# A change to a kernel

A Trainium2 kernel in raw Bass. Each change is traced through the code before it is run; then its result is given, and at the end why.

## The inputs

From the reference program:

~~~python
kernel_name = 'mk_early_fusion_d1_tok_img1024_r4_4831ce'
~~~

The reference program's inputs, by name, type and shape:

~~~text
x: float32 [16, 3, 96, 96]
txt: float32 [16, 32, 256]
L0_tok_cls_token: float32 [1, 1, 256]
L0_tok_cls_pos_embedding: float32 [1, 1, 256]
L0_tok_ln1_g: float32 [768]
L0_tok_ln1_b: float32 [768]
L0_tok_W: float32 [768, 256]
L0_tok_bias: float32 [256]
L0_tok_ln2_g: float32 [256]
L0_tok_ln2_b: float32 [256]
L0_attn_wq: float32 [256, 256]
L0_attn_wk: float32 [256, 256]
L0_attn_wv: float32 [256, 256]
L0_ffn_shared_up: float32 [1, 256, 1024]
L0_ffn_shared_down: float32 [1, 1024, 256]
L0_ffn_routed_up: float32 [8, 256, 1024]
L0_ffn_routed_down: float32 [8, 1024, 256]
L0_ffn_router_w: float32 [256, 8]
~~~

## The kernel

This version passes the check below. Parts that the changes do not touch are left out, as marked.

~~~python
from contextlib import ExitStack
import concourse.bass as bass
from concourse import mybir
F32 = mybir.dt.float32
F32R = mybir.dt.float32r
I32 = mybir.dt.int32
U32 = mybir.dt.uint32
ALU = mybir.AluOpType
ACT = mybir.ActivationFunctionType
AX = mybir.AxisListType
P = 128
NB, NPATCH, NTXT, D, F, NE = 16, 36, 32, 256, 1024, 8
# ... lines 13 to 15 left out
EPS = 1e-5
KD = D // P
KF = F // P
TOK, NTOK = 96, 6
SHORT = NB * NPATCH % P
TROWS = [SHORT] + [P] * (NB * NPATCH // P)
NPT = len(TROWS)
FIRST = [sum(TROWS[:i]) for i in range(NPT)]
AROWS = [SHORT + 1] + TROWS[1:]
KP = PATCH // P
GB = 4
NG = NB // GB
GT = GB * SEQ
QSCALE = 1.0 / 16.0
NT = -(-T // P)
TPAD = NT * P
ROWS = [min(P, T - P * i) for i in range(NT)]
LAG = 3
SG = 3
NSG = NT // SG
SN = SG * P
# ... lines 37 to 43 stand in the diff
GROUPS_OF = [-(-min(SN * (q + 1), T) // GT) for q in range(NSG)]
FREE_ROWS = 13
EMPTY_AT = 4
S_VALID, S_RANK, S_THR, S_TILE = 0, NT, NT + NE, NT + NE + CAP
S_TOK = S_TILE + TILES
S_SPARE = S_TOK + NT
S_ONE = S_SPARE + 1
NSMALL = S_ONE + NE
def fusion_layer(nc, patches, txt, cls_token, cls_pos, ln1_gb, tok_w, tok_bias, ln2_g, ln2_b,
                 wq, wk, wv, w_up, w_dn, router_w, c_mats, c_small, c_pe, c_rope, out):
    ctx = ExitStack()
    early = ExitStack()
    shared = ExitStack()
    def sb(name, shape, dt=F32, where=ctx, side="left"):
        return where.enter_context(nc.sbuf_tensor(name, shape, dt, side=side))
    def sem(name):
        return ctx.enter_context(nc.semaphore(name))
    xn_d = nc.dram_tensor("normalized_tokens", [T + P, D], F32).ap()
    base_d = nc.dram_tensor("residual_tokens", [T, D], F32).ap()
    with ctx:
        mats = sb("mats", [P, 3, P])
# ... lines 65 to 68 left out
        stage = sb("stage", [P, 2, UPW])
# ... lines 70 to 74 left out
        eplace = sb("eplace", [1, TILES], I32)
        ekeep = sb("ekeep", [1, 2, TILES])
        ytab = sb("ytab", [1, 2, TILES])
        additions = sb("additions", [1, TILES], I32)
        tend_int = sb("tend_int", [1, NE], I32)
        rw = sb("rw", [P, KD, NE])
        rws = sb("rws", [P, 2, KD, NE], F32R)
        st2 = sb("st2", [SEQ, NG, GB, 6])
        mv2 = sb("mv2", [SEQ, NG, GB, 2])
        rs2 = sb("rs2", [SEQ, NG, GB])
        nb2 = sb("nb2", [SEQ, NG, GB])
        sp2 = sb("sp2", [SEQ, NG, GB])
        token = sb("token", [P, NT])
        slot = sb("slot", [P, 2 * NT])
        lane = sb("lane", [P, 2 * NT])
        mark = sb("mark", [P, 2 * NT])
        turn_count = sb("turn_count", [P, 2 * NT])
        lanes = sb("lanes", [P, P])
        tile_from = sb("tile_from", [P, TILES])
        gate = sb("gate", [P, TILES])
        dest = sb("dest", [P, TILES], I32)
# ... lines 96 to 101 stand in the diff
        before_y = ExitStack()
        hn2 = sb("hn2", [SEQ, 2, GB, D], where=before_y)
        rout = sb("rout", [P, 8, NT * NE], where=before_y)
        rpick = sb("rpick", [P, 2, NT * NE], where=before_y)
        rsel = sb("rsel", [P, (NT + 1) * NE], where=before_y)
        rcmp = sb("rcmp", [P, NE * CAP], where=before_y)
        zero = sb("zero", [P, D], where=before_y)
        sb("gap2", [P, 152], where=before_y)
        base = sb("base", [P, NT, D], where=before_y)
        before_y.close()
        xy_all = sb("xy_all", [P, TILES, D])
        ring0 = early.enter_context(nc.sbuf_tensor("ring0", [P, 2 * EW], F32))
        n = KP * D
        tw = ring0[:, 0:n].rearrange("p (k d) -> p k d", k=KP)
        pe = ring0[:, n:n + NPT * D].rearrange("p (i d) -> p i d", i=NPT)
        n += NPT * D
        wqk = ring0[:, n:n + 2 * KD * D].rearrange("p (w k d) -> p w k d", w=2, k=KD)
        n += 2 * KD * D
        wvs = ring0[:, n:n + KD * D].rearrange("p (k d) -> p k d", k=KD)
        slots12 = ExitStack()
        xp = sb("xp", [P, NPT, PATCH], where=slots12)
# ... lines 123 to 136 left out
        tn = sb("tn", [P, NPT, D], where=slots12)
        xtxt = sb("xtxt", [P, NG, D], where=slots12)
        h = sb("h", [SEQ, NB, D], where=slots12)
        vv = sb("vv", [SEQ, 2, GB, D], where=slots12)
        slots12.close()
        sb("slots12", [P, 4 * EW], where=early)
        turned = ExitStack()
        lturn = sb("lturn", [NE, TPAD], where=turned)
        turned.close()
        in_lane = sb("in_lane", [P, 2 * NT, P], where=early)
        above = sb("above", [P, 2 * NT, TILES], where=early)
        in_tile = sb("in_tile", [P, 2 * NT, TILES], where=early)
        told = sb("told", [P, 2 * NT, 2, TILES], where=early)
        tok = ExitStack()
        xT = sb("xT", [P, 2, KP, P], where=tok)
        tt = sb("tt", [P, NPT, D], where=tok)
        vecs = sb("vecs", [P, 2, D], where=tok)
        biasr = sb("biasr", [1, D], where=tok)
        tst = sb("tst", [P, 2 * NPT, 12], where=tok)
        tmv = sb("tmv", [P, 2 * NPT, 2], where=tok)
# ... lines 157 to 163 stand in the diff
        shared.close()
        hgT = sb("hgT", [P, 2, 2, KF, P], F32R, side="right")
        ps = ctx.enter_context(nc.psum_tensor("ps", [P, 8, 512], F32))
        patches_in = [sem(f"patches_in{i}") for i in range(NPT)]
        tok_w_in, tok_vec_in, consts_in = sem("tok_w_in"), sem("tok_vec_in"), sem("consts_in")
        attn_w_in, cls_in, router_in = sem("attn_w_in"), sem("cls_in"), sem("router_in")
        s_dve = sem("dve_chain")
        s_pool = sem("pool_chain")
        half_ready = sem("half_ready")
        t_stats, t_rstd, t_shift = sem("t_stats"), sem("t_rstd"), sem("t_shift")
        t_normed, t_tr, t_aff, t_gain = sem("t_normed"), sem("t_tr"), sem("t_aff"), sem("t_gain")
        t_mm, t_stats2, t_rstd2, t_done = sem("t_mm"), sem("t_stats2"), sem("t_rstd2"), sem("t_done")
        bias_in, pe_ready, ones_ready = sem("bias_in"), sem("pe_ready"), sem("ones_ready")
        first_in = sem("first_in")
        pe_in, rope_in, text_in = [sem(f"pe_in{i}") for i in range(NPT)], sem("rope_in"), sem("text_in")
        rows_of_text_in = sem("rows_of_text_in")
        x_stats, x_rstd, x_normed = sem("text_stats"), sem("text_rstd"), sem("text_normed")
        img_in = [sem(f"img_in{i}") for i in range(NPT)]
        a_stats, a_rstd, a_normed, a_tr, a_hT = (sem(n) for n in ("a_stats", "a_rstd", "a_normed", "a_tr", "a_hT"))
        a_norm_in, a_low, a_whi, a_w = sem("a_norm_in"), sem("a_low"), sem("a_whi"), sem("a_w")
        a_qk, a_rope, a_v, a_vs = (sem(n) for n in ("a_qk", "a_rope", "a_v", "a_vs"))
        a_scores, a_sub, a_exp, a_pT, a_pTs = (sem(n) for n in ("a_scores", "a_sub", "a_exp", "a_pT", "a_pTs"))
        a_pv, a_h2 = sem("a_pv"), sem("a_h2")
        f_shift = sem("f_shift")
        f_stats, f_rstd, f_normed, f_base, f_tr, f_hi, f_lo = (
            sem(n) for n in ("f_stats", "f_rstd", "f_normed", "f_base", "f_tr", "f_hi", "f_lo"))
        pads, rws_ready, logits = sem("pads"), sem("rws_ready"), sem("logits")
        l_turned, l_taken = sem("l_turned"), sem("l_taken")
        r_sub, r_exp, r_mask, r_prefix, r_tiles = (
            sem(n) for n in ("r_sub", "r_exp", "r_mask", "r_prefix", "r_tiles"))
        r_told, r_table_mm, r_table = sem("r_told"), sem("r_table_mm"), sem("r_table")
        xn_out = [sem(f"xn_out{i}") for i in range(2)]
        base_kept, base_in = sem("base_kept"), [sem(f"base_in{q}") for q in range(NSG)]
        trash_in = sem("trash_in")
        rows_in = [sem(f"rows_in{i}") for i in range(4)]
        p_high = sem("p_high")
# ... lines 200 to 206 stand in the diff
        e_up, e_act, e_tr, e_hi, e_lo = (sem(n) for n in ("e_up", "e_act", "e_tr", "e_hi", "e_lo"))
        ffn_done, y_ready, y_out = sem("ffn_done"), sem("y_ready"), sem("y_out")
        r_additions = sem("r_additions")
        base_out, rows_free = sem("base_out"), sem("rows_free")
        def parts_of(i):
            p, parts = FIRST[i], []
            while p < FIRST[i] + TROWS[i]:
                n = min(NPATCH - p % NPATCH, FIRST[i] + TROWS[i] - p)
                parts.append((p // NPATCH, p % NPATCH, p - FIRST[i], n))
                p += n
            return parts
        def runs_of(i):
            runs = []
            for b, first, row, n in parts_of(i):
                if runs and n == NPATCH and runs[-1][4] == NPATCH:
                    runs[-1][1] += 1
                else:
                    runs.append([b, 1, first, row, n])
            return runs
        LAST_TILE = [max(i for i in range(NPT) if FIRST[i] < GB * NPATCH * (g + 1)) for g in range(NG)]
# ... lines 227 to 245 left out
        LANES, TABLE, TABLE_AT = 128, 256, 15
# ... lines 247 to 259 left out
        def _(sp):
# ... lines 261 to 301 left out
            def load_base(q):
                i0, i1 = SG * q, min(SG * (q + 1), T // P)
# ... lines 304 to 323 left out
            sp.dma_start(base[0:ROWS[NT - 1], NT - 1, :], base_d[P * (NT - 1):T, :]).then_inc(base_in[NSG - 1], 16)
            def store_base(q):
                i0, i1 = SG * q, min(SG * (q + 1), T // P)
                sp.wait_ge(s_base, SG * (q + 1))
                sp.dma_start(out[P * i0:P * i1, :].rearrange("(i p) d -> p i d", p=P), base[:, i0:i1, :]).then_inc(base_out, 16)
            def place_rows(t):
                sp.wait_ge(rows_in[t % 4], 16 * (t // 4 + 1))
                if t >= 2:
                    sp.wait_ge(x_tr, t - 1)
                sp.dma_start(xg[:, t % 2, :], xy_all[:, t, :]).then_inc(x_in[t % 2], 16)
            store_base(0)
            place_rows(0)
            place_rows(1)
            store_base(1)
            store_base(2)
            sp.dma_start(out[P * (NT - 1):T, :], base[0:ROWS[NT - 1], NT - 1, :]).then_inc(base_out, 16)
            for t in range(2, TILES):
                place_rows(t)
            sp.wait_ge(y_out, 16 * TILES)
        @block.gpsimd
        def _(pool):
            link_count = [0]
            def link(ins):
# ... lines 347 to 356 stand in the diff
            def split(x, part, c0, c1):
                pool.wait_ge(w_in[part], 16 * (x + 1))
                hi, lo = (ring[:, x % RING, v, UPW * part + c0:UPW * part + c1] for v in range(2))
# ... lines 360 to 372 stand in the diff
                    return
                last.then_inc(w_free, 1)
                if part == 1:
                    turn_done(x)
                load_weights(2 * x + part + 2)
            link(nc.gpsimd.memset(half_neg[:, :], -0.5))
            pool.sem_inc(half_ready, 1)
            pool.dma_start(tt[SHORT:SHORT + 1, 0, :], cls_token).then_inc(cls_in, 16)
            pool.dma_start(pe[SHORT:SHORT + 1, 0, :], cls_pos).then_inc(cls_in, 16)
            nc.gpsimd.memset(trs[:, :], 1.0).then_inc(ones_ready, 1)
            nc.gpsimd.memset(hT_n[:, :, :, T:TPAD].bitcast(F32), 0.0).then_inc(pads, 1)
            def root(o, i, n, done):
                nc.gpsimd.tensor_tensor(o, i, half_neg[0:n, 0:o.shape[-1]], ALU.pow).then_inc(done, 1)
            def attention_root(i):
                pool.wait_ge(a_stats, i + 1)
                r = AROWS[i]
                root(ars[0:r, i:i + 1], amv[0:r, i, 1:2], r, a_rstd)
            def text_norm():
                pool.wait_ge(x_stats, 1)
                root(xrs[:, :], xmv[:, :, 1], P, x_rstd)
                pool.wait_ge(x_rstd, 1)
                for j in range(NG):
                    nc.gpsimd.tensor_scalar(xtxt[:, j, :], xtxt[:, j, :], xmv[:, j, 0:1], xrs[:, j:j + 1], ALU.subtract,
# ... lines 396 to 417 left out
            PIECE = UPW // 4
            def piece(x, n):
                part, k = n // 4, n % 4
                last = split(x, part, PIECE * k, PIECE * (k + 1))
                if k == 3:
                    last.then_inc(w_free, 1)
                    if part == 1:
                        turn_done(x)
                    load_weights(2 * x + part + 2)
# ... lines 427 to 436 left out
            load_weights(0)
# ... lines 438 to 444 left out
            load_weights(1)
# ... lines 446 to 467 left out
            piece(1, 0)
            piece(1, 1)
            flat_root(2)
            piece(1, 2)
            piece(1, 3)
            flat_root(3)
            for n in range(4, 8):
                piece(1, n)
            def gather_rows(t0, t1):
                for t in range(t0, t1):
                    if t >= 4:
                        pool.wait_ge(rows_in[t % 4], 16 * (t // 4))
                    pool.indirect_dma_start(
                        xy_all[:, t, :], None, xn_d,
                        bass.IndirectOffsetOnAxis(ap=dest[:, t:t + 1].bitcast(U32), axis=0)).then_inc(rows_in[t % 4], 16)
            def add_rows(t0, t1):
                for t in range(t0, t1):
                    if t >= 1:
                        pool.wait_ge(y_out, pool.value_load(additions[0:1, t:t + 1], min_val=16, max_val=16 * TILES))
                        pool.sem_inc(rows_free, 1)
# ... lines 488 to 505 stand in the diff
            prepare_half(4, 0)
            gather_rows(15, 17)
            prepare_half(4, 1)
            gather_rows(17, 19)
            add_rows(0, 1)
            prepare_half(5, 0)
            gather_rows(19, 21)
            add_rows(1, 2)
            prepare_half(5, 1)
            gather_rows(21, 23)
            add_rows(2, 3)
            prepare_half(6, 0)
            gather_rows(23, 25)
            prepare_half(6, 1)
            add_rows(3, 4)
            prepare_half(7, 0)
            add_rows(4, 5)
            prepare_half(7, 1)
            add_rows(5, 6)
            prepare_half(8, 0, 0, UPW // 2)
            add_rows(6, 8)
            prepare_half(8, 0, UPW // 2, UPW)
            add_rows(8, 10)
            prepare_half(8, 1, 0, UPW // 2)
            add_rows(10, 11)
            prepare_half(8, 1, UPW // 2, UPW)
            add_rows(11, TILES)
        @block.scalar
        def _(act):
# ... lines 535 to 558 left out
            def attention_copy(k):
                act.wait_ge(a_tr, k + 1)
                for o, i in placings(k, 0):
                    last = nc.scalar.activation(o, i, ACT.Copy)
                last.then_inc(a_hT, 1)
            def attention_values(g):
# ... lines 565 to 567 left out
                nc.scalar.activation(vv[:, g % 2, :, :].rearrange("p (a b) d -> p a (b d)", a=2),
                                     ps[0:SEQ, 6:8, :], ACT.Copy).then_inc(a_vs, 1)
# ... lines 570 to 577 left out
            def attention_probs(g):
# ... lines 579 to 581 left out
                nc.scalar.activation(prT[:, :, :], ps[0:SEQ, 6, 0:GT].rearrange("p (b s) -> p b s", b=GB),
                                     ACT.Copy).then_inc(a_pTs, 1)
# ... lines 584 to 592 left out
            def flat_base(g):
                for b in range(GB):
                    last = nc.scalar.activation(h[:, GB * g + b, :], h[:, GB * g + b, :], ACT.Identity,
                                                bias=nb2[:, g, b:b + 1], scale=sp2[:, g, b:b + 1])
                last.then_inc(f_base, 1)
            def flat_high(g):
                act.wait_ge(f_tr, g + 1)
                for c in range(KD):
                    nc.scalar.activation(hT_n[:, 0, c, GT * g:GT * (g + 1)], flat_ps(g, c), ACT.Copy).then_inc(f_hi, 1)
# ... lines 602 to 624 left out
            attention_norm(4)
            attention_values(0)
            attention_copy(8)
            for g in range(NG):
                attention_exp(g)
                attention_probs(g)
                if g >= 1:
                    flat_norm(g - 1)
                if g + 1 < NG:
                    attention_values(g + 1)
                if 1 <= g < NG - 1:
                    flat_high(g - 1)
                    flat_base(g - 1)
            def shared_act(n0, n1):
                for n in range(n0, n1):
                    act.wait_ge(s_up, n + 1)
                    up = ps[:, up_bank[n % 2], 0:SN]
                    if n >= HB:
                        act.wait_ge(s_down, n - HB + 1)
                    nc.scalar.activation(hid[:, n % HB, 0, :], up, ACT.Gelu)
                    nc.scalar.activation(up, up, ACT.Gelu).then_inc(s_act, 1)
# ... lines 646 to 659 stand in the diff
            flat_base(2)
            shared_act(3, 4)
            flat_norm(3)
            shared_act(4, 5)
            logits_copy(0)
            flat_high(3)
# ... lines 666 to 680 stand in the diff
                    act.wait_ge(e_up, 2 * s + 2)
                nc.scalar.activation(xgT[:, c, 0, :, :], ps[:, 4, 0:KD * P].rearrange("p (k t) -> p k t", k=KD),
                                     ACT.Copy).then_inc(x_hi, 1)
            for s in (-2, -1):
                x_high(s, s % 2, first=True)
            def step(s, c, first=False, x=True, up=True, tr=True):
                if x:
                    x_high(s, c, first)
                if up:
                    if not (first and s < 1):
                        act.wait_ge(e_tr, 2 * s)
                    for half in range(2):
                        act.wait_ge(e_up, 2 * s + (3 + half))
                        nc.scalar.activation(hg[:, 1 - c, 512 * half:512 * (half + 1)], ps[:, hidden_bank + half, :],
                                             ACT.Gelu).then_inc(e_act, 1)
                if tr:
                    if not (first and s < 2):
                        act.wait_ge(ffn_done, s)
                    for half in range(2):
                        act.wait_ge(e_tr, 2 * s + (1 + half))
                        nc.scalar.activation(hgT[:, c, 0, 4 * half:4 * half + 4, :],
                                             ps[:, turned_bank + half, :].rearrange("p (k t) -> p k t", k=4),
                                             ACT.Copy).then_inc(e_hi, 1)
            run_steps(act, step)
        @block.tensor
        def _(te):
            def transpose(o, i, n):
                return nc.tensor.transpose(o, i, ident[0:n, 0:n])
            def ring_place(turn):
                return nc.s_assert_within(turn % 4, 0, RING - 1,
                                          skip_runtime_bounds_check_because="eplace is made of a place in the ring")
# ... lines 712 to 794 left out
            def flat_transposes(g):
# ... lines 796 to 799 left out
                elif g == 3:
# ... lines 801 to 819 left out
            def router(q):
# ... lines 821 to 825 left out
                split_product(ps[0:NE, 7, 0:SN],
                              [([rws[:, v, c, :] for v in range(2)],
                                [hT_n[:, v, c, SN * q:SN * (q + 1)] for v in range(2)])
                               for c in range(KD)]).then_inc(l_turned, 1)
            def router_turn():
                te.wait_ge(l_taken, NSG)
                for i in range(NT):
                    last = transpose(ps[:, 7, SN + NE * i:SN + NE * (i + 1)], lturn[:, P * i:P * (i + 1)], NE)
                last.then_inc(logits, 1)
            def shared_up(n0, n1):
                for n in range(n0, n1):
                    q, f = n // KF, n % KF
# ... lines 838 to 840 left out
                    split_product(ps[:, up_bank[n % 2], 0:SN],
                                  [([ring[:, 0, v, F * c + P * f:F * c + P * (f + 1)] for v in range(2)],
                                    [hT_n[:, v, c, SN * q:SN * (q + 1)] for v in range(2)]) for c in range(KD)]
                                  ).then_inc(s_up, 1)
            def shared_down(n0, n1):
                for n in range(n0, n1):
                    q, f = n // KF, n % KF
# ... lines 848 to 851 left out
                    elif f == 0:
                        te.wait_ge(s_base, SG * q)
                    for j in range(SG):
                        a = [hid[:, n % HB, v, P * j:P * (j + 1)] for v in range(2)]
                        b = [ring[:, 0, v, UPW + D * f:UPW + D * (f + 1)] for v in range(2)]
                        for m, (x, y) in enumerate(((0, 0), (0, 1), (1, 0))):
                            last = nc.tensor.matmul(ps[:, down_bank[j], 0:D], a[x], b[y], start=f == 0 and m == 0,
                                                    stop=f == KF - 1 and m == 2)
# ... lines 860 to 895 left out
            te.wait_ge(w_ready, 4)
# ... lines 897 to 919 left out
            shared_steps(10, TABLE_AT)
# ... lines 921 to 926 left out
            last.then_inc(r_table_mm, 1)
            shared_steps(TABLE_AT, NSG * KF)
            te.wait_ge(r_tiles, 1)
            first_turn = te.value_load(eplace[0:1, 0:1], min_val=4, max_val=4 * NX + RING)
            for n in range(NSG * KF - LAG, NSG * KF):
                shared_down(n, n + 1)
                if n + 1 < NSG * KF:
                    x_transposes(n + 1 - NSG * KF, (n + 1 - NSG * KF) % 2, first=True)
            te.wait_ge(s_down, NSG * KF)
            te.sem_inc(ffn_done, 1)
            def step(s, c, first=False, x=True, up=True, tr=True):
                if x:
                    x_transposes(s, c, first)
                if up:
# ... lines 941 to 943 left out
                    else:
                        turn = te.value_load(eplace[0:1, bass.ds(s + 1, 1)], min_val=4, max_val=4 * NX + RING)
                    te.wait_ge(w_ready, turn + 1)
                    place = ring_place(turn)
                    w = ring[:, bass.ds(place, 1), :, :].rearrange("p a v n -> p (a v) n")
# ... lines 949 to 966 left out
                if not (first and s < 1):
# ... lines 968 to 970 left out
                    turn = te.value_load(eplace[0:1, bass.ds(s - 1, 1)], min_val=4, max_val=4 * NX + RING)
                    place = ring_place(turn)
                    w = ring[:, bass.ds(place, 1), :, :].rearrange("p a v n -> p (a v) n")
                    split_product(ps[:, 5, 0:D],
                                  [([hgT[:, 1 - c, v, k, :] for v in range(2)],
                                    [w[:, v, UPW + D * k:UPW + D * (k + 1)] for v in range(2)])
                                   for k in range(KF)]).then_inc(ffn_done, 1)
            run_steps(te, step)
        @block.vector
        def _(dve):
# ... lines 981 to 999 left out
            def tok_stats2(i):
# ... lines 1001 to 1008 left out
                v.scalar_tensor_tensor(out=tt[0:r, i, :], in0=o, scalar=tmv[0:r, n, 0:1], in1=vecs[0:r, 0, :],
                                       op0=ALU.subtract, op1=ALU.mult).then_inc(t_gain, 1)
# ... lines 1011 to 1040 left out
            def attention_low(k):
                dve.wait_ge(a_hT, k + 1)
                for (o, i), (high, _) in zip(placings(k, 1), placings(k, 0)):
                    last = v.tensor_tensor(o, i, high.bitcast(F32), ALU.subtract)
                last.then_inc(a_low, 1)
            def attention_weights():
                dve.wait_ge(a_whi, 1)
                v.tensor_tensor(wqk2[:, 1, :, :, :], wqk[:, :, :, :], wqk2[:, 0, :, :, :].bitcast(F32), ALU.subtract)
                v.tensor_tensor(wv2[:, 1, :, :], wvs[:, :, :], wv2[:, 0, :, :].bitcast(F32),
                                ALU.subtract).then_inc(a_w, 1)
# ... lines 1051 to 1059 left out
            def attention_rope(g):
                v.tensor_tensor(qk[:, 0, :, :], qk[:, 0, :, :], ps[:, 4:6, 0:GT], ALU.add)
                v.tensor_tensor(qk[:, 1, :, :], qk[:, 1, :, :], ps[:, 2:4, 0:GT], ALU.subtract).then_inc(a_rope, 1)
# ... lines 1063 to 1095 left out
            def flat_low(g):
                cols = slice(GT * g, GT * (g + 1))
                for c in range(KD):
                    dve.wait_ge(f_hi, KD * g + c + 1)
                    last = v.tensor_tensor(hT_n[:, 1, c, cols], flat_ps(g, c), hT_n[:, 0, c, cols].bitcast(F32), ALU.subtract)
# ... lines 1101 to 1150 left out
            v.tensor_tensor(rws[:, 1, :, :], rw[:, :, :], rws[:, 0, :, :].bitcast(F32), ALU.subtract).then_inc(rws_ready, 1)
            def shared_parts(n0, n1):
                for n in range(n0, n1):
                    dve.wait_ge(s_act, n + 1)
                    v.tensor_tensor(hid[:, n % HB, 1, :], ps[:, up_bank[n % 2], 0:SN], hid[:, n % HB, 0, :].bitcast(F32),
                                    ALU.subtract).then_inc(s_lo, 1)
            def shared_end(i0, i1):
                for i in range(i0, i1):
                    dve.wait_ge(s_down, KF * (i // SG + 1))
                    dve.wait_ge(base_in[i // SG], 16 * (1 + i // SG // (NSG - 1)))
                    r = ROWS[i]
                    v.tensor_tensor(base[0:r, i, :], base[0:r, i, :], ps[0:r, down_bank[i % SG], 0:D], ALU.add).then_inc(s_base, 1)
            for g in range(NG):
                attention_softmax(g)
                if g >= 1:
                    flat_stats(g - 1)
                attention_sums(g)
                if g + 1 < NG:
                    attention_turn(g + 1)
                if g >= 1:
                    flat_shift(g - 1)
                if g + 1 < NG:
                    attention_rope(g + 1)
                if g == NG - 1:
                    shared_parts(0, 1)
                attention_end(g)
                if 1 <= g < NG - 1:
                    flat_low(g - 1)
            flat_stats(3)
            shared_parts(1, 2)
            flat_low(2)
            shared_parts(2, 3)
            flat_shift(3)
# ... lines 1184 to 1189 stand in the diff
            dve.wait_ge(logits, 1)
            lg = n3(ps[:, 7, SN:SN + NT * NE])
            link(v.tensor_reduce(rsm[:, 0, :], lg, AX.X, ALU.max))
            v.tensor_tensor(n3(rout[:, 0, :]), lg, over_e(rsm[:, 0, :]), ALU.subtract).then_inc(r_sub, 1)
            dve.wait_ge(r_exp, 1)
            link(v.tensor_reduce(rsm[:, 1, :], n3(rout[:, 1, :]), AX.X, ALU.add))
            link(v.reciprocal(rsm[:, 2, :], rsm[:, 1, :]))
            link(v.tensor_tensor(n3(rout[:, 2, :]), n3(rout[:, 1, :]), over_e(rsm[:, 2, :]), ALU.mult))
            shared_parts(6, 7)
            for k in range(2):
                pk, gk = rout[:, 2 + k, :], rsm[:, 3 + k, :]
                pick = rpick[:, k, :]
                link(v.tensor_reduce(gk, n3(pk), AX.X, ALU.max))
                link(v.tensor_tensor(n3(rout[:, 4, :]), n3(pk), over_e(gk), ALU.is_equal))
                link(v.tensor_tensor(n3(rout[:, 4, :]), n3(rout[:, 4, :]), rank, ALU.mult))
                link(v.tensor_reduce(rsm[:, 5 + k, :], n3(rout[:, 4, :]), AX.X, ALU.max))
                link(v.tensor_tensor(n3(pick), over_e(rsm[:, 5 + k, :]), rank, ALU.is_equal))
                if k == 0:
                    link(v.scalar_tensor_tensor(out=rout[:, 3, :], in0=pick, scalar=-2.0, in1=pk,
                                                op0=ALU.mult, op1=ALU.add))
                    shared_parts(7, 8)
            link(v.tensor_tensor(rsel[:, 0:NE * NT], rpick[:, 0, :], rpick[:, 1, :], ALU.add))
            v.memset(rsel[:, NE * NT:], 0.0)
            v.tensor_tensor(n3(rsel[:, 0:NE * NT]), n3(rsel[:, 0:NE * NT]),
                            over_e(small[:, S_VALID:S_VALID + NT]), ALU.mult).then_inc(r_mask, 1)
# ... lines 1215 to 1220 stand in the diff
            c3 = rcmp[:, :].rearrange("p (e k) -> p e k", k=CAP)
            link(v.tensor_tensor(c3, rtab[:, 0, :].unsqueeze(2).to_broadcast([P, NE, CAP]),
                                 small[:, S_THR:S_THR + CAP].unsqueeze(1).to_broadcast([P, NE, CAP]), ALU.is_gt))
            link(v.tensor_reduce(rtab[:, 1, :], c3, AX.X, ALU.add))
            link(v.tensor_tensor_scan(rtab[:, 2, :], small[:, S_ONE:S_ONE + NE], rtab[:, 1, :], 0.0, ALU.mult, ALU.add))
            link(v.tensor_scalar(unused[:, :], rtab[:, 2, NE - 1:NE], -1.0, float(TILES), ALU.mult, ALU.add))
            link(v.tensor_scalar(rtab[:, 2, EMPTY_AT:], rtab[:, 2, EMPTY_AT:], unused[:, :], None, ALU.add))
            link(v.tensor_tensor(rtab[:, 3, :], rtab[:, 2, :], rtab[:, 1, :], ALU.subtract))
            link(v.tensor_scalar(rtab[:, 3, :], rtab[:, 3, :], float(P), None, ALU.mult))
# ... lines 1230 to 1235 stand in the diff
            link(last)
            link(v.tensor_copy(tend_int[:, :], rtab[0:1, 2, :]))
            TO = 2 * NT
            link(v.tensor_tensor(above[:, :, :], slot[:, :].unsqueeze(2).to_broadcast([P, TO, TILES]),
                                 tile_from[:, :].unsqueeze(1).to_broadcast([P, TO, TILES]), ALU.is_ge))
            link(v.tensor_reduce(turn_count[:, :], above[:, :, :], AX.X, ALU.add))
# ... lines 1242 to 1247 stand in the diff
                                 token[:, :].unsqueeze(1).to_broadcast([P, 2, NT]),
                                 lane[:, :].rearrange("p (k n) -> p k n", k=2), ALU.subtract))
            v.tensor_tensor(told[:, :, 0, :], in_tile[:, :, :], mark[:, :].unsqueeze(2).to_broadcast([P, TO, TILES]), ALU.mult)
# ... lines 1251 to 1259 stand in the diff
            link(v.tensor_reduce(etab[:, :], e3, AX.X, ALU.add))
            link(v.tensor_scalar(etab[:, :], etab[:, :], float(NE - 1), None, ALU.min))
            link(v.tensor_scalar(ekeep[:, 0, :], etab[0:1, :], float(RING - 1), float(-RING), ALU.is_ge, ALU.mult))
            link(v.tensor_scalar(ekeep[:, 1, :], etab[0:1, :], float(2 * RING - 1), float(-RING), ALU.is_ge, ALU.mult))
            link(v.tensor_tensor(ekeep[:, 0, :], ekeep[:, 0, :], ekeep[:, 1, :], ALU.add))
            link(v.tensor_scalar(ekeep[:, 1, :], etab[0:1, :], 5.0, 5.0, ALU.mult, ALU.add))
            v.tensor_tensor(eplace[:, :], ekeep[:, 0, :], ekeep[:, 1, :], ALU.add).then_inc(r_tiles, 1)
            tile_no = small[0:1, S_TILE:S_TILE + TILES]
            link(v.tensor_tensor(e3[0:1], e3[0:1], rtab[0:1, 2, :].unsqueeze(1).to_broadcast([1, TILES, NE]), ALU.mult))
            link(v.tensor_reduce(ytab[:, 0, :], e3[0:1], AX.X, ALU.max))
            first = rtab[0:1, 2, EMPTY_AT - 1:EMPTY_AT]
            link(v.tensor_tensor(unused[0:1, :], unused[0:1, :], first, ALU.add))
            link(v.tensor_scalar(ytab[:, 1, :], tile_no, unused[0:1, :], None, ALU.min))
            link(v.scalar_tensor_tensor(out=ytab[:, 1, :], in0=tile_no, scalar=first, in1=ytab[:, 1, :],
                                        op0=ALU.is_ge, op1=ALU.mult))
            link(v.tensor_tensor(ytab[:, 0, :], ytab[:, 0, :], ytab[:, 1, :], ALU.max))
            v.tensor_scalar(additions[:, :], ytab[:, 0, :], 1.0, 16.0, ALU.max, ALU.mult).then_inc(r_additions, 1)
            dve.wait_ge(r_table_mm, 1)
# ... lines 1278 to 1308 stand in the diff
                if tr:
                    for half in range(2):
                        dve.wait_ge(e_hi, 2 * s + (1 + half))
                        v.tensor_tensor(hgT[:, c, 1, 4 * half:4 * half + 4, :],
                                        ps[:, turned_bank + half, :].rearrange("p (k t) -> p k t", k=4),
                                        hgT[:, c, 0, 4 * half:4 * half + 4, :].bitcast(F32),
                                        ALU.subtract).then_inc(e_lo, 1)
                if not (first and s < 1):
                    dve.wait_ge(ffn_done, s + 1)
                    v.tensor_scalar(xy_all[:, bass.ds(s - 1, 1), :].rearrange("p a d -> p (a d)"), ps[:, 5, 0:D],
                                    gate[:, bass.ds(s - 1, 1)], None, ALU.mult).then_inc(y_ready, 1)
            run_steps(dve, step)
def kernel(**inputs):
    import numpy as np
    import concourse.bacc as bacc
    from concourse.bass_utils import run_bass_kernel_spmd
    a = {k.removeprefix("L0_"): np.asarray(v) for k, v in inputs.items()}
    f32 = np.float32
    side, ps = 6, 16
    patches = a["x"].reshape(NB, 3, side, ps, side, ps).transpose(0, 2, 4, 3, 5, 1).reshape(NB * NPATCH, PATCH)
# ... lines 1329 to 1346 left out
    arrays = {
# ... lines 1348 to 1351 left out
        "w_up": up.reshape(NX, KD, P, F).transpose(0, 2, 1, 3).reshape(NX, P, UPW),
        "w_dn": down.reshape(NX, KF, P, D).transpose(0, 2, 1, 3).reshape(NX, P, UPW),
# ... lines 1354 to 1364 left out
~~~

## The check

Each version is built for the chip and then run in the instruction-level simulator with its race detector on. The run must end, and the outputs must be finite and agree with the reference within bounds. A version can fail by a data race, a semaphore race, a deadlock, NaN or inf, wrong values, a read of memory that it has not written, or a refusal by the build. The simulator fills memory that was never written with NaN and refuses most reads of bytes that still belong to an earlier tile. The race detector takes semaphore waits and drains, with what follows from them, as order. Queue order serves between TensorE's matmuls and transposes, except in the row-tile case below; on another engine it does not order a compute instruction's write after an earlier compute instruction's read, whatever the distance. It also counts as data races, when nothing orders them, two engines on one PSUM bank and 32-partition quadrant, reads included; two matmuls from different row tiles of one tiling mode into one bank and quadrant; and two Pool instructions in which different Q7 cores both read or both write the same 16 partitions, the cores being counted from each operand's start partition. A wait on an engine's compute instruction covers its earlier compute instructions. Most reads of SBUF or PSUM bytes last written under another tensor's name are refused, padding included.

## Change 1, to the kernel above

~~~diff
--- before.py
+++ after.py
@@ -37,7 +37,7 @@
 TILES = (2 * T - 1) // P + NE
 CAP = -(-T // P)
 RING = 4
-HB = 5
+HB = 4
 EW = 2 * KD * F
 UPW = KD * F
 NX = NE + 1
@@ -96,6 +96,9 @@
         turning = ExitStack()
         qk = sb("qk", [P, 2, 2, GT], where=turning)
         turning.close()
+        sharing = ExitStack()
+        hid = sb("hid", [P, HB, 2, SN], F32R, where=sharing)
+        sharing.close()
         xgT = sb("xgT", [P, 2, 2, KD, P], F32R)
         hg = sb("hg", [P, 2, F])
         xg = sb("xg", [P, 2, D])
@@ -157,7 +160,6 @@
         trs = sb("trs", [P, 2 * NPT], where=tok)
         tnb = sb("tnb", [P, NPT], where=tok)
         tok.close()
-        hid = sb("hid", [P, HB, 2, SN], F32R, where=early)
         early.close()
         ring = sb("ring", [P, RING, 2, EW], F32R)
         hT_n = sb("hT_n", [P, 2, KD, TPAD], F32R, shared, "right")
@@ -200,7 +202,7 @@
         slot_free = sem("slot_free")
         empty_row = sem("empty_row")
         w_in = [sem(f"w_in{i}") for i in range(2)]
-        w_free, w_ready = sem("w_free"), sem("w_ready")
+        w_free, w_free_low, w_ready = sem("w_free"), sem("w_free_low"), sem("w_ready")
         s_up, s_act, s_lo, s_down, s_base = (sem(n) for n in ("s_up", "s_act", "s_lo", "s_down", "s_base"))
         x_in = [sem(f"x_in{i}") for i in range(2)]
         x_tr, x_hi, x_lo = sem("x_tr"), sem("x_hi"), sem("x_lo")
@@ -347,10 +349,15 @@
                 link_count[0] += 1
                 ins.then_inc(s_pool, 1)
                 pool.wait_ge(s_pool, link_count[0])
+            def half_split(m):
+                if m // 2 in (2, 3):
+                    pool.wait_ge(w_free_low, m - 3)
+                else:
+                    pool.wait_ge(w_free, m + 1 if m < 4 else m - 3)
             def load_weights(n):
                 if n < 2 * NX:
                     if n >= 2:
-                        pool.wait_ge(w_free, n - 1)
+                        half_split(n - 2)
                     pool.dma_start(stage[:, n % 2, :], (w_up, w_dn)[n % 2][n // 2, :, :]).then_inc(w_in[n % 2], 16)
             def tiles_before(x):
                 return pool.value_load(tend_int[0:1, x - 1:x], min_val=0, max_val=TILES)
@@ -360,13 +367,13 @@
                 link(nc.gpsimd.tensor_scalar(hi, stage[:, part, c0:c1], 1.0, 0.0, ALU.mult, ALU.add))
                 return nc.gpsimd.tensor_tensor(lo, stage[:, part, c0:c1], hi.bitcast(F32), ALU.subtract)
             def turn_done(x):
-                pool.wait_ge(w_free, 2 * x + 2)
+                half_split(2 * x + 1)
                 pool.sem_inc(w_ready, 4)
             def prepare_half(x, part, c0=0, c1=UPW):
                 if x > RING and part == 0 and c0 == 0:
                     pool.wait_ge(ffn_done, tiles_before(x - RING) + 1)
                     pool.sem_inc(slot_free, 1)
-                elif x in (RING - 1, RING) and part == 0:
+                elif x == RING and part == 0:
                     pool.wait_ge(ffn_done, 1)
                 last = split(x, part, c0, c1)
                 if c1 < UPW:
@@ -488,18 +495,18 @@
                     pool.wait_ge(y_ready, t + 1)
                     pool.indirect_dma_start(out, bass.IndirectOffsetOnAxis(ap=dest[:, t:t + 1].bitcast(U32), axis=0),
                                             xy_all[:, t, :], None, compute_op=ALU.add).then_inc(y_out, 16)
+            load_weights(6)
             pool.wait_ge(r_table, 1)
             pool.wait_ge(trash_in, 32)
             for n in range(2):
                 pool.wait_ge(xn_out[n], 16 * (NG // 2))
-            gather_rows(0, 6)
-            load_weights(6)
-            gather_rows(6, 10)
+            gather_rows(0, 4)
             load_weights(7)
             turn_done(2)
-            gather_rows(10, FREE_ROWS)
-            prepare_half(3, 0)
-            prepare_half(3, 1)
+            gather_rows(4, FREE_ROWS)
+            load_weights(8)
+            load_weights(9)
+            turn_done(3)
             pool.wait_ge(base_out, 16 * (NSG + 1))
             pool.wait_ge(r_additions, 1)
             gather_rows(13, 15)
@@ -646,14 +653,16 @@
             def logits_copy(q):
                 act.wait_ge(l_turned, q + 1)
                 nc.scalar.activation(lturn[:, SN * q:SN * (q + 1)], ps[0:NE, 7, 0:SN], ACT.Copy).then_inc(l_taken, 1)
-            def expert_high(n):
+            def expert_high(x, n):
                 part, k = n // 4, n % 4
                 if k == 0:
-                    act.wait_ge(w_in[part], 16 * 3)
-                if n == 0:
+                    act.wait_ge(w_in[part], 16 * (x + 1))
+                if n == 0 and x == 2:
                     act.wait_ge(base_kept, 16 * NG)
+                elif n == 0:
+                    act.wait_ge(r_table_mm, 1)
                 c = slice(UPW * part + 512 * k, UPW * part + 512 * (k + 1))
-                nc.scalar.activation(ring[:, 2, 0, c], stage[:, part, 512 * k:512 * (k + 1)], ACT.Copy).then_inc(p_high, 1)
+                nc.scalar.activation(ring[:, x, 0, c], stage[:, part, 512 * k:512 * (k + 1)], ACT.Copy).then_inc(p_high, 1)
             shared_act(0, 2)
             flat_high(2)
             shared_act(2, 3)
@@ -666,15 +675,14 @@
             shared_act(5, 6)
             logits_copy(1)
             logits_copy(2)
+            flat_base(3)
             act.wait_ge(r_sub, 1)
             nc.scalar.activation(rout[:, 1, :], rout[:, 0, :], ACT.Exp).then_inc(r_exp, 1)
             shared_act(6, 8)
-            flat_base(3)
-            shared_act(8, 11)
-            for n in range(8):
-                shared_act(11 + n, 12 + n)
-                expert_high(n)
-            shared_act(19, NSG * KF)
+            for x in (2, 3):
+                for n in range(8):
+                    shared_act(8 * (x - 1) + n, 8 * (x - 1) + n + 1)
+                    expert_high(x, n)
             def x_high(s, c, first=False):
                 act.wait_ge(x_tr, s + 3)
                 if not (first and s < 0):
@@ -1184,6 +1192,14 @@
             shared_parts(3, 5)
             flat_low(3)
             shared_parts(5, 6)
+            def expert_low(x, n):
+                part, k = n // 4, n % 4
+                dve.wait_ge(p_high, 8 * (x - 2) + n + 1)
+                c = slice(UPW * part + 512 * k, UPW * part + 512 * (k + 1))
+                last = v.tensor_tensor(ring[:, x, 1, c], stage[:, part, 512 * k:512 * (k + 1)],
+                                       ring[:, x, 0, c].bitcast(F32), ALU.subtract)
+                if k == 3:
+                    last.then_inc(w_free_low, 1)
             n3 = lambda a: a.rearrange("p (n e) -> p n e", e=NE)
             over_e = lambda a: a.unsqueeze(2).to_broadcast([P, NT, NE])
             rank = small[:, S_RANK:S_RANK + NE].unsqueeze(1).to_broadcast([P, NT, NE])
@@ -1215,6 +1231,7 @@
             shared_parts(8, 9)
             shared_end(0, SG)
             shared_parts(9, 10)
+            expert_low(2, 0)
             dve.wait_ge(r_prefix, 1)
             link(v.tensor_copy(rtab[:, 0, :], ps[:, 6, NE * NT:NE * (NT + 1)]))
             v.tensor_scalar(lanes[:, :], ps[:, 6, LANES:LANES + P], -float(P), None, ALU.add)
@@ -1230,6 +1247,7 @@
             link(v.tensor_tensor(n3(rout[:, 5, :]), n3(ps[:, 6, 0:NE * NT]),
                                  rtab[:, 3, :].unsqueeze(1).to_broadcast([P, NT, NE]), ALU.add))
             shared_parts(10, 11)
+            expert_low(2, 1)
             for k in range(2):
                 link(v.tensor_tensor(rout[:, 6 + k, :], rout[:, 5, :], rpick[:, k, :], ALU.mult))
                 last = v.tensor_reduce(slot[:, NT * k:NT * (k + 1)], n3(rout[:, 6 + k, :]), AX.X, ALU.add)
@@ -1242,6 +1260,7 @@
             link(v.scalar_tensor_tensor(out=lane[:, :], in0=turn_count[:, :], scalar=-float(P), in1=slot[:, :],
                                         op0=ALU.mult, op1=ALU.add))
             shared_parts(11, 12)
+            expert_low(2, 2)
             v.tensor_copy(in_tile[:, :, TILES - 1:], above[:, :, TILES - 1:])
             v.tensor_tensor(in_tile[:, :, 0:TILES - 1], above[:, :, 0:TILES - 1], above[:, :, 1:TILES], ALU.subtract)
             link(v.tensor_tensor(mark[:, :].rearrange("p (k n) -> p k n", k=2),
@@ -1251,9 +1270,13 @@
             v.tensor_tensor(told[:, :, 1, :], in_tile[:, :, :],
                             rsm[:, 3:5, :].rearrange("p k n -> p (k n)").unsqueeze(2).to_broadcast([P, TO, TILES]), ALU.mult)
             shared_parts(12, 13)
+            expert_low(2, 3)
             v.tensor_tensor(in_lane[:, :, :], lanes[:, :].unsqueeze(1).to_broadcast([P, TO, P]),
                             lane[:, :].unsqueeze(2).to_broadcast([P, TO, P]), ALU.is_equal).then_inc(r_told, 1)
-            shared_parts(13, TABLE_AT)
+            shared_parts(13, 14)
+            expert_low(2, 4)
+            shared_parts(14, TABLE_AT)
+            expert_low(2, 5)
             e3 = ecmp[:, :].rearrange("p (t e) -> p t e", e=NE)
             link(v.tensor_tensor(e3, small[:, S_TILE:S_TILE + TILES].unsqueeze(2).to_broadcast([P, TILES, NE]),
                                  rtab[:, 2, :].unsqueeze(1).to_broadcast([P, TILES, NE]), ALU.is_ge))
@@ -1278,31 +1301,25 @@
             v.tensor_copy(gate[:, :], ps[:, 6, TABLE + TILES:TABLE + 2 * TILES])
             v.tensor_scalar(dest[:, :], ps[:, 6, TABLE:TABLE + TILES], small[:, S_SPARE:S_SPARE + 1], None,
                             ALU.add).then_inc(r_table, 1)
-            def expert_low(n):
-                part, k = n // 4, n % 4
-                dve.wait_ge(p_high, n + 1)
-                c = slice(UPW * part + 512 * k, UPW * part + 512 * (k + 1))
-                last = v.tensor_tensor(ring[:, 2, 1, c], stage[:, part, 512 * k:512 * (k + 1)],
-                                       ring[:, 2, 0, c].bitcast(F32), ALU.subtract)
-                if k == 3:
-                    last.then_inc(w_free, 1)
             shared_parts(TABLE_AT, TABLE_AT + 1)
-            for n in range(8):
-                expert_low(n)
-                if n < 2:
-                    shared_parts(TABLE_AT + 1 + n, TABLE_AT + 2 + n)
-                elif n == 2:
-                    shared_end(SG, 2 * SG)
-                else:
-                    shared_parts(TABLE_AT + n, TABLE_AT + 1 + n)
+            expert_low(2, 6)
+            expert_low(2, 7)
+            shared_parts(TABLE_AT + 1, TABLE_AT + 3)
+            expert_low(3, 0)
+            shared_parts(TABLE_AT + 3, TABLE_AT + 4)
+            shared_end(SG, 2 * SG)
+            for n in range(1, 6):
+                expert_low(3, n)
+                shared_parts(TABLE_AT + 3 + n, TABLE_AT + 4 + n)
             def x_low(s, c, first=False):
                 dve.wait_ge(x_hi, s + 3)
                 v.tensor_tensor(xgT[:, c, 1, :, :], ps[:, 4, 0:KD * P].rearrange("p (k t) -> p k t", k=KD),
                                 xgT[:, c, 0, :, :].bitcast(F32), ALU.subtract).then_inc(x_lo, 1)
-            shared_parts(3 * KF - 1, 3 * KF)
             for s in (-2, -1):
                 x_low(s, s % 2, first=True)
             shared_end(2 * SG, NT)
+            expert_low(3, 6)
+            expert_low(3, 7)
             def step(s, c, first=False, x=True, up=True, tr=True):
                 if x:
                     x_low(s, c, first)
~~~

### Trace

1. The hunks, in order.
- `HB` 5 to 4: slots of `hid`, the `s_down` wait of `shared_act`.
- `hid` moves before `xgT`, in a stack closed at once.
- The old `hid` in `early` goes.
- New semaphore `w_free_low`.
- `half_split(m)` replaces the `w_free` wait of `load_weights`.
- `turn_done` uses `half_split(2x+1)`; the `ffn_done` ≥ 1 wait of `prepare_half` holds for x = 4 only.
- Pool order: `load_weights(6)` earlier, `prepare_half(3, ·)` replaced by loads 8, 9 and `turn_done(3)`.
- `expert_high(x, n)` writes `ring[:, x, 0]`; x = 3 waits on `r_table_mm`.
- ScalarE order: `flat_base(3)` earlier, experts 2 and 3 interleaved with `shared_act(8..23)`.
- `expert_low(x, n)` increments `w_free_low`; its calls are spread through VectorE's routing code, (3,6) and (3,7) after `x_low`.

2. Constants. `shared_act(8*(x-1)+n, ...)` ends at 23 = `NSG*KF - 1`, so NSG = 3 and NT = 9. `gather_rows(23, 25)` gives TILES = 25. UPW = 2048, SN = 384.

3. Where does `hid` lie? `sharing.close()` frees it, so the next allocations start at its base. `hid` is 4·2·384·4 = 12288 bytes. `xgT` is 2·2·2·128·4 = 4096 bytes, `hg` is 2·1024·4 = 8192 bytes. `hid` covers exactly `xgT` and `hg`, and stops short of `xg`. `qk` starts at the same base: 4·GT·4 bytes; with NT = 9, T ≤ 1152, GT ≤ 288, at most 4608 bytes. One slot is 3072 bytes: slot 0 is bytes 0–3071, slot 1 is 3072–6143, with high half 3072–4607 and low half 4608–6143.

4. Does `hid` overwrite `qk` while attention uses it? `shared_act(0, 2)` writes slot 0 and the high half of slot 1 after `act.wait_ge(s_up, n+1)`. On ScalarE it follows `attention_exp(3)` and `attention_probs(3)`. `s_up` comes from TensorE matmuls; the TensorE order against the score matmuls of group 3 is left out. The waits inside `attention_exp` are also left out. On VectorE, `shared_parts(0, 1)` follows `attention_softmax(3)` and waits on `s_act` ≥ 1. `attention_rope` last runs in trip g = 2. The printed lines show no fault, and the step stays open.

5. Does `xgT` overwrite `hid` while it is read? `x_high(s, s % 2, first=True)` runs for s = −2 (c = 0) and −1 (c = 1). Each c is 2048 bytes: c = 0 high 0–1023, low 1024–2047; c = 1 high 2048–3071, low 3072–4095. The last shared trips map n % 4: 20→0, 21→1, 22→2, 23→3.
- TensorE tail: `shared_down(21)`, `x_transposes(-2)`, `shared_down(22)`, `x_transposes(-1)`, `shared_down(23)`.
- `shared_down(20)` is issued earlier, in `shared_steps` with LAG = 3.
- `x_high(-2)` waits `x_tr` ≥ 1, a transpose issued after downs 20 and 21. The Trainium skill, "TensorE: Matmul & The Clock Gate", states that matmuls complete in program order, and a transpose is a matmul. Slots 0 and 1 are read out by then.
- VectorE's access to slots 0 and 1 (`shared_parts` 20, 21) precedes the downs through `s_lo`; that wait stands in omitted lines 848–851, and the downs read the low half it writes.
- `x_low(-1)` writes 3072–4095, in slot 1, after `x_hi` ≥ 2, hence after `x_tr` ≥ 2. Slots 2 and 3 are untouched by `xgT`.
This overlap is ordered by `act.wait_ge(x_tr, s + 3)`.

6. `hg` over slots 1–3. The first write is in `step` with `act.wait_ge(e_up, 2*s + 3 + half)`; the up products are issued after `te.wait_ge(s_down, NSG*KF)`, so all 24 downs have finished. No read of `hid` follows.

7. HB = 4 against LAG = 3. `shared_act(n)` waits `s_down` ≥ n − 3, meaning down(n−4). With the lag, down(n−3) accompanies up(n), so down(n−4) is issued before act(n) is needed. No cycle for n = 4, 12 or 23.

8. Weight counts. Pool increments `w_free` for halves 0–3 (values 1–4), then halves 8–17 (5–14). VectorE increments `w_free_low` for halves 4–7 (1–4).
- m = 0..3: `w_free` ≥ 1..4.
- m = 4..7: `w_free_low` ≥ 1..4.
- m = 8: `w_free` ≥ 5; m = 17: ≥ 14.
Each semaphore now has one incrementing engine. Load 6 waits for low(2,3), load 7 for low(2,7), load 8 for low(3,3), load 9 for low(3,7). Each low waited on `p_high` ≥ 8(x−2)+n+1, so ScalarE's read of `stage` is covered. `w_in[part]` ≥ 64 for x = 3 is the fourth load on each part. The counts agree.

9. Is there a cycle in the interleave? ScalarE runs act(8+n), high(2,n), then act(16+n), high(3,n).
- low(2,0) needs act(8); low(2,5) needs act(13), after `shared_parts(14)`. low(2,7) needs act(15), after `shared_parts(15, 16)`.
- high(3,0) follows act(16) and needs load 6 and `r_table_mm`; TensorE gives `r_table_mm` before up(15), from `r_told`, which follows low(2,3).
- VectorE `shared_parts(16, 18)` needs act(17), behind high(3,0): met.
- `shared_end(3, 6)` needs `s_down` ≥ 16, down(15), issued with up(18). It follows parts(18). Down(16) waits `s_base` ≥ 6, and goes with up(19); parts(19) comes after `shared_end`. Act(19) needs only `s_down` ≥ 16.
- n = 1..5 gives parts 19..23, complete.
- high(3,4) needs load 7: Pool passes `r_table`, `trash_in`, `xn_out`, gathers 0–3 and `w_free_low` ≥ 2; `r_table` and `w_free_low` come earlier on VectorE.
- `x_low(-2)` needs `x_hi`, after high(3,7), which needs nothing later from VectorE. `xg` comes from gathers 0, 1 and `store_base(0)`.
- `turn_done(2)` and `turn_done(3)` follow low(2,7) and low(3,7). `base_out` ≥ 64 needs `shared_end(6, 9)`, done before.
No cycle appears.

10. What lies under `ring[:, 3]`? `ring` starts where `ring0` does; a slot is 2·EW floats. `ring0` is slot 0, `slots12` slots 1–2, so slot 3 (32768 bytes) covers `in_lane` (9216), `above` (1800), `in_tile` (1800), `told` (3600), plus `lturn` and the `tok` tiles. The old `hid` lay there, which the `ffn_done` wait protected. Now high(3,0) waits `r_table_mm`, the matmul reading `in_lane` and `told`, behind `r_told`, which covers VectorE's earlier use of `above` and `in_tile`. `lturn` is read by `router_turn`, before `logits`. Later VectorE lines use `ecmp`, `rtab`, `ytab`, none in slot 3. Ordered.

11. `ring[:, 2]` over `slots12`. high(2,0) keeps `base_kept`, which needs `flat_base(3)`, now earlier on the same queue. `flat_base` has no printed wait: it reads `nb2`, `sp2` and rewrites `h`. It still follows `flat_norm(3)` and `flat_high(3)`, whose `f_tr` ≥ 4 lies behind the norm, as for `flat_base(2)`. VectorE's `flat_shift(3)` precedes `shared_parts(3, 5)`; the `f_shift` wait belongs to `flat_norm`, whose lines are left out. The move loses the `r_sub` wait, but `logits_copy(2)` waits `l_turned` ≥ 3, whose router reads the low half from `flat_low(3)`, later on VectorE than `flat_shift(3)`. That chain closes it.

12. Slot 0 refill. `prepare_half(4, 0)` still waits `ffn_done` ≥ 1. Xy rows below 13 avoid `base` by `FREE_ROWS`; gathers 4–12 keep their `rows_in` waits. Space does not grow: `hid` fits under live names. Operands are those of the old `expert_low`.

13. No certain fault was found. The riskiest new access is `x_high(-2)` writing `xgT` over `hid`, closed by `act.wait_ge(x_tr, s + 3)`; the `qk` overlap rests on omitted lines. The version is expected to pass.

Verdict before the run: it passes the check (chance of passing: 72 in 100).

### Result

The version passed the check. It also gave the right result on a Trainium2 chip.

## Why change 1 passed

A near version failed with a semaphore race:

~~~text
SemaphoreRace: DVE (I-4495) increments semaphore 202:w_free from 4 to 5 and is not ordered after Pool (I-360)'s wait for it >= 4, which can be met by Pool (I-358) (incremented it to 4) and also by this update: on hardware the wait may pass after either.
~~~

From that version to this one:

~~~diff
--- before.py
+++ after.py
@@ -203,5 +203,5 @@
         empty_row = sem("empty_row")
         w_in = [sem(f"w_in{i}") for i in range(2)]
-        w_free, w_ready = sem("w_free"), sem("w_ready")
+        w_free, w_free_low, w_ready = sem("w_free"), sem("w_free_low"), sem("w_ready")
         s_up, s_act, s_lo, s_down, s_base = (sem(n) for n in ("s_up", "s_act", "s_lo", "s_down", "s_base"))
         x_in = [sem(f"x_in{i}") for i in range(2)]
@@ -350,8 +350,13 @@
                 ins.then_inc(s_pool, 1)
                 pool.wait_ge(s_pool, link_count[0])
+            def half_split(m):
+                if m // 2 in (2, 3):
+                    pool.wait_ge(w_free_low, m - 3)
+                else:
+                    pool.wait_ge(w_free, m + 1 if m < 4 else m - 3)
             def load_weights(n):
                 if n < 2 * NX:
                     if n >= 2:
-                        pool.wait_ge(w_free, n - 1)
+                        half_split(n - 2)
                     pool.dma_start(stage[:, n % 2, :], (w_up, w_dn)[n % 2][n // 2, :, :]).then_inc(w_in[n % 2], 16)
             def tiles_before(x):
@@ -363,5 +368,5 @@
                 return nc.gpsimd.tensor_tensor(lo, stage[:, part, c0:c1], hi.bitcast(F32), ALU.subtract)
             def turn_done(x):
-                pool.wait_ge(w_free, 2 * x + 2)
+                half_split(2 * x + 1)
                 pool.sem_inc(w_ready, 4)
             def prepare_half(x, part, c0=0, c1=UPW):
@@ -1195,5 +1200,5 @@
                                        ring[:, x, 0, c].bitcast(F32), ALU.subtract)
                 if k == 3:
-                    last.then_inc(w_free, 1)
+                    last.then_inc(w_free_low, 1)
             n3 = lambda a: a.rearrange("p (n e) -> p n e", e=NE)
             over_e = lambda a: a.unsqueeze(2).to_broadcast([P, NT, NE])
~~~

The weak place is the counting of freed `stage` halves. The change moves `expert_low(2, ·)` early into VectorE's routing code. With one semaphore, `w_free` had two incrementing engines. Pool's `piece(1, 7)` raises it to 4, and `turn_done(1)` waits `w_free` ≥ 2·1+2 = 4. The first VectorE increment comes from `expert_low(2, 3)`, 4 to 5. I-4495, I-360 and I-358 of the message are likely these three.

The rule comes from the message: an increment that is ordered neither after a wait nor after the increments which that wait counts can be the one that meets it. `expert_low(2, 3)` depends on `p_high` and `w_in[0]` ≥ 48, that is load 4, issued before `piece(1, 4..7)`. Nothing ties it to that wait or to the increment to 4. If VectorE came first, `w_ready` would rise by 4 while the low half of expert 1 was still being written (not run).

`last.then_inc(w_free_low, 1)` and `half_split` give each semaphore one engine: m = 0..3 waits `w_free` ≥ 1..4, m = 4..7 waits `w_free_low` ≥ 1..4, m = 8..17 waits `w_free` ≥ 5..14.

The earlier passing kernel also incremented `w_free` from VectorE. There the first such increment, in `expert_low(3)`, came after `shared_parts(17, 18)`, whose `shared_act(17, 18)` follows `expert_high(4)` on ScalarE. `expert_high(4)` waits `w_in[1]` ≥ 48, that is load 5, which Pool issues after its waits for `w_free` ≥ 4. In the near version `expert_low(2, 3)` follows only `expert_high(2, 3)`, so it no longer stands behind load 5.

The trace in hindsight. Step 8 decided it: one incrementing engine per semaphore, with thresholds 1–4, 1–4 and 5–14, all recounted. It did not say what a shared `w_free` would break, and step 13 ranked the `hid`/`xgT` overlap higher.

One detail of step 4 is false: `shared_act(0, 2)` writes only the high halves of slots 0 and 1 (`hid[:, n % HB, 0, :]`); the low half of slot 0 is written by VectorE's `shared_parts(0, 1)`. The verdict does not rest on it.

Steps 4, 5 (the `s_lo` wait), 7 (the lag inside `shared_steps`), 9 and 11 rested on left-out lines. Step 10's "`ecmp`, `rtab`, `ytab`, none in slot 3" was a guess for `ecmp` and `rtab`, whose allocations are not printed. Step 12's use of `FREE_ROWS` was not computed. The detector found no race on the `qk`, `xgT`, `hg` or `ring[:, 3]` overlaps, and no deadlock.

To carry over. When a change moves one engine's increments of a counting semaphore earlier, list every wait on that semaphore and check that each increment from another engine is ordered after the waits it could otherwise meet, or after the increments that those waits count.
